# Three-layer relational graph convolution with mean aggregation over normalised node features

A Trainium2 kernel in raw Bass, and a series of changes to it. Each change is traced through the code, then its result is given.

The kernel normalises the 1250 rows of `x` in ten tiles, appends type embeddings and applies three graph layers with three relations and a root matrix each. The 40000 edges are turned into a count matrix `counts`: in 160 groups of 250 edges, TensorE multiplies one-hot rows from a ring of four slots, and VectorE adds each result into a window of 12 columns. Weights, messages and node features are split into a high and a low part, made by ScalarE and VectorE, and TensorE sums three products of the weight and feature parts, and two of the message parts with `counts`, in the PSUM tensors `pair` and `trio`. The sync queue loads inputs and weights, while GpSimd makes constants, part of the one-hot rows and the maxima across partitions. Every engine has its own program in one block, and only counting semaphores order the engines against each other.

## The inputs

The reference program's inputs, by name, type and shape:

~~~text
x: float32 [1250, 768]
src: int32 [40000]
dst: int32 [40000]
edge_type_3: int32 [40000]
node_type_3: int32 [1250]
L0_gnn_node_emb: float32 [3, 128]
L0_gnn_w_rel1: float32 [3, 896, 896]
L0_gnn_w_root1: float32 [896, 896]
L0_gnn_b1: float32 [896]
L0_gnn_w_rel2: float32 [3, 896, 768]
L0_gnn_w_root2: float32 [896, 768]
L0_gnn_b2: float32 [768]
L0_gnn_w_rel3: float32 [3, 768, 768]
L0_gnn_w_root3: float32 [768, 768]
L0_gnn_b3: float32 [768]
~~~

## The kernel

This version passes the check below. Parts that the changes do not touch are left out, as marked.

~~~python
from contextlib import ExitStack
import concourse.bass as bass
from concourse import mybir
P = 128
N = 1250
NODE_TILES = (N + P - 1) // P
FULL_ROWS = (NODE_TILES - 1) * P
LAST_ROWS = N - FULL_ROWS
IN_CH = 768
TYPE_DIM = 128
RELS = 3
MATS = RELS + 1
EDGES = 40000
K_TILES = (7, 7, 6)
T = (7, 6, 6)
LAYERS = 3
FIRST = (0, T[0], T[0] + T[1])
BLOCKS = sum(T)
CHUNKS = ((0, 417), (417, 417), (834, 416))
CHUNK = 417
BANK = 512
H0_CHUNKS = tuple((c, min(BANK, N - c)) for c in range(0, N, BANK))
SUB = 125
SUBS = 2
GROUPS = EDGES // (SUB * SUBS)
HALVES = 2
GP = GROUPS // HALVES
HE = EDGES // GP
WIN = 12
WIN_COLS = NODE_TILES * RELS * WIN
N_PAD = 1264
LAST_WIN = N_PAD - WIN
RING = 4
FAR_STEPS = 7
SCANS0 = K_TILES[0]
EARLY = 2
ROUNDS = GROUPS // RING
ROUNDS_FIRST = 3
ROUNDS_SPLIT = 2
EARLY_ROUNDS = NODE_TILES + K_TILES[0] + ROUNDS_SPLIT
TINY = 1e-30
EXPONENT = 0x7F800000
INVERSE_BITS = float(254 << 23)
TOP = 2.0 ** 14
K_BOUND = 1024.0
LN_BOUND = 27.8
EPS = 1e-5
# ... lines 48 to 50 left out
ALU = mybir.AluOpType
ACT = mybir.ActivationFunctionType
AX = mybir.AxisListType
RMAX = bass.bass_isa.ReduceOp.max
RING_CREDIT = RING
BANK_CREDIT = 2
SLOT_CREDIT = 4
STORE_CREDIT = 64
RESID_CREDIT = 32
DONE_CREDIT = 1
SRC_CREDIT = 1
SRC_B_CREDIT = 1
SCAN_INC = 2 * 16
OWN_INC = MATS * 16
OWN0 = 2
IN0 = 2 * OWN_INC
LAST = LAYERS - 1
START = (EARLY, 0, 1)
ROOT_SET = 1
def used_before(l, t):
    return OWN0 + 4 * (FIRST[l] + t) if l < LAST else OWN0 + 4 * FIRST[l] + 2 * t
def in_before(l, t):
    block = 2 * (SCAN_INC + OWN_INC)
    return IN0 + block * (FIRST[l] + t) if l < LAST else IN0 + block * FIRST[l] + 2 * OWN_INC * t
def scans(l):
    return 2 if l < LAST else 0
def w_scaled_at(l):
    return 2 + 2 * l
def m_scaled_at(l):
    return 3 + 2 * l
class Steps:
    def __init__(self, eng, semaphore):
        self.eng, self.semaphore, self.base, self.count = eng, semaphore, 0, 0
    def then(self, instruction):
        self.count += 1
        instruction.then_inc(self.semaphore, 1)
        self.eng.wait_ge(self.semaphore, self.base + self.count)
def gnn_kernel(nc, x, src, dst, edge_type, node_type, node_emb,
               w_rel1, w_root1, b1, w_rel2, w_root2, b2, w_rel3, w_root3, b3, out):
# ... lines 90 to 92 left out
    with ExitStack() as ctx:
        def sb(name, shape, dt):
            return ctx.enter_context(nc.sbuf_tensor(name, shape, dt))
        def sem(name):
            return ctx.enter_context(nc.semaphore(name))
# ... lines 98 to 125 left out
        def rows_of(k, n=1):
            return flat_a[0:GP, k * HE:(k + n) * HE]
# ... lines 128 to 164 left out
        far = flat_i[0:SUB, used + 2:used + 10]
        ring_keys = flat_i[0:SUB, used + 10:used + 10 + RING]
        gate = flat_i[0:SUB, used + 14:used + 15 + RING]
        shifts = flat_i[0:SUB, used + 20:used + 21]
        assert used + 21 <= RELS * N
        src_squares = part[0:SUB, 0:RING * P // 2].bitcast(F16).rearrange("p (s c) -> p s c", s=RING)
        resid = flat_b[:, 0:2 * NODE_TILES * P].rearrange("p (s j c) -> p s j c", s=2, j=NODE_TILES)
        pair = ctx.enter_context(nc.psum_tensor("pair", [P, 2, BANK], F32))
        trio = ctx.enter_context(nc.psum_tensor("trio", [P, 2, 3, BANK], F32))
        edges_in, x_in, small_in = sem("edges_in"), sem("x_in"), sem("small_in")
        consts_made, counts_zeroed = sem("consts_made"), sem("counts_zeroed")
        keys_made, keys_turned, keys_kept = sem("keys_made"), sem("keys_turned"), sem("keys_kept")
        rows_made, rows_kept = sem("rows_made"), sem("rows_kept")
        main_hot, src_hot, ring_keyed = sem("main_hot"), sem("src_hot"), sem("ring_keyed")
        src_squared, src_hot_b = sem("src_squared"), sem("src_hot_b")
        group_counted, group_added = sem("group_counted"), sem("group_added")
        far_hot, far_counted, far_added = sem("far_hot"), sem("far_counted"), sem("far_added")
        counts_done = sem("counts_done")
        degrees_ready, degrees_taken, inverted = sem("degrees_ready"), sem("degrees_taken"), sem("inverted")
        var_ready, std_ready, x_normed = sem("var_ready"), sem("std_ready"), sem("x_normed")
        h0_ready, h0_hi, h0_lo = sem("h0_ready"), sem("h0_hi"), sem("h0_lo")
        scan_in, scan_used = (sem("scan_in_a"), sem("scan_in_b")), sem("scan_used")
        w_in, w_hi, w_used = sem("w_in"), sem("w_hi"), sem("w_used")
        max_local, max_over_all, scales_ready = sem("max_local"), sem("max_over_all"), sem("scales_ready")
        msg_ready, msg_hi, msg_split = sem("msg_ready"), sem("msg_hi"), sem("msg_split")
        root_ready, root_taken = sem("root_ready"), sem("root_taken")
        rel_ready, rel_taken, rel_added = sem("rel_ready"), sem("rel_taken"), sem("rel_added")
        h_scaled, h_hi, block_done = sem("h_scaled"), sem("h_hi"), sem("block_done")
        resid_in, out_turned, out_added, stored = sem("resid_in"), sem("out_turned"), sem("out_added"), sem("stored")
        bias_turned = sem("bias_turned")
        dve_step, far_step = sem("dve_step"), sem("far_step")
        def own_view(l, half):
            ks = 4 if half == 0 else K_TILES[l] - 4
            return ks, w_raw[:, 0:ks * MATS * P]
        block = ctx.enter_context(nc.Block())
        @block.sync
        def _(sp):
            for a, arr in enumerate((dst, src, edge_type)):
                sp.dma_start(ed[:, a], arr.rearrange("(h p i) -> p h i", h=HALVES, p=GP)
                             ).then_inc(edges_in, 16)
            for r in range(RELS):
                sp.dma_start(type_i[r:r + 1, :], node_type.rearrange("(a n) -> a n", a=1)
                             ).then_inc(small_in, 16)
            sp.dma_start(emb, node_emb).then_inc(small_in, 16)
            for l in range(LAYERS):
                sp.dma_start(bias_rows[FIRST[l]:FIRST[l] + T[l], :],
                             bias[l].rearrange("(t p) -> t p", p=P)).then_inc(small_in, 16)
            sp.dma_start(x_sb[:, 0:NODE_TILES - 1, :],
                         x[0:FULL_ROWS, :].rearrange("(j p) c -> p j c", p=P)).then_inc(x_in, 16)
            sp.dma_start(x_sb[0:LAST_ROWS, NODE_TILES - 1, :], x[FULL_ROWS:N, :]).then_inc(x_in, 16)
            def load_scan(l, kt, half):
                cols = T[l] * P
                for q in range(2):
                    sp.dma_start(w_raw[:, q * cols:(q + 1) * cols],
                                 mats[l][2 * half + q][bass.ds(kt * P, P), :]).then_inc(w_in, 16)
            def load_own(l, t, half):
                ks, raw = own_view(l, half)
                view = raw.rearrange("p (k m e) -> p k m e", k=ks, m=MATS)
                for m in range(MATS):
                    rows = mats[l][m][half * 4 * P:(half * 4 + ks) * P, bass.ds(t * P, P)]
                    sp.dma_start(view[:, :, m, :], rows.rearrange("(k p) e -> p k e", p=P)
                                 ).then_inc(w_in, 16)
            for n in range(SCANS0):
                if n >= 2:
                    sp.wait_ge(scan_used, n - 1)
                for m in range(MATS):
                    sp.dma_start(scan_bufs[n % 2][:, m * T[0] * P:(m + 1) * T[0] * P],
                                 mats[0][m][n * P:(n + 1) * P, :]).then_inc(scan_in[n % 2], 16)
            sp.wait_ge(rows_kept, 1)
            load_own(0, 0, 0)
            sp.wait_ge(w_used, 1)
            load_own(0, 0, 1)
            def block_loads(l, t, next_l, next_t):
                before = used_before(l, t)
                for half in range(scans(l)):
                    sp.wait_ge(w_used, before + half)
                    load_scan(l + 1, t, half)
                if l == LAST:
                    slot = sp.snap(t % 2)
                    sp.wait_ge(stored, 32 * t + STORE_CREDIT - 32)
                    sp.wait_ge(resid_in, 32 * t + RESID_CREDIT)
                    for j0, nj, rows in ((0, NODE_TILES - 1, P), (NODE_TILES - 1, 1, LAST_ROWS)):
                        sp.dma_start(
                            resid[0:rows, bass.ds(slot, 1), j0:j0 + nj, :].rearrange("p s j c -> p (s j) c"),
                            x[j0 * P:j0 * P + nj * rows, bass.ds(t * P, P)].rearrange("(j p) c -> p j c", p=rows)
                        ).then_inc(resid_in, 16)
                if next_l is not None:
                    for half in range(2):
                        sp.wait_ge(w_used, before + scans(l) + half)
                        load_own(next_l, next_t, half)
            for l in range(LAYERS):
                if l == LAST:
                    sp.wait_ge(root_ready, FIRST[LAST])
                with sp.Fori(0, T[l] - 1) as t:
                    block_loads(l, t, l, t + 1)
                block_loads(l, T[l] - 1, l + 1 if l < LAST else None, 0)
        @block.gpsimd
        def _(pool):
            pool.iota(iota_i, [[1, WIN_COLS]], base=0, channel_multiplier=0).then_inc(consts_made, 1)
            pool.iota(part_id_i, [[0, 1]], base=0, channel_multiplier=1).then_inc(consts_made, 1)
            pool.memset(ident[:], 1.0).then_inc(consts_made, 1)
            pool.wait_ge(consts_made, 3)
            pool.affine_select(out=ident[:], in_=ident[:], compare_op=ALU.is_equal, fill=0.0, base=0,
                               pattern=[[-1, P]], channel_multiplier=1).then_inc(consts_made, 1)
            pool.memset(ones_h[:], 1.0).then_inc(consts_made, 1)
            pool.memset(one[:], 1.0).then_inc(consts_made, 1)
            pool.memset(counts[:, NODE_TILES // 2:], 0.0).then_inc(counts_zeroed, 1)
            def join(n):
                pool.wait_ge(max_local, n)
                pool.partition_all_reduce(over_all[:], local[:], P, RMAX).then_inc(max_over_all, 1)
            join(1)
            join(2)
            pool.wait_ge(keys_kept, 2)
            with pool.Fori(0, GROUPS // RING) as it:
                pool.wait_ge(src_hot, it * RING + SRC_CREDIT)
                pool.tensor_copy(ring_keys, keys_t[:, 1, 0, bass.ds(it * RING, RING)]).then_inc(ring_keyed, 1)
                pool.wait_ge(ring_keyed, it + 1)
                pool.tensor_tensor(gate[:, RING:RING + 1], ident[0:SUB, 0:1], ident[0:SUB, 0:1], ALU.mult)
                for slot in range(RING):
                    g = it * RING + slot
                    pool.wait_ge(group_counted, g + RING_CREDIT - RING + 1)
                    pool.tensor_tensor(gate[:, slot:slot + 1], ident[0:SUB, 0:1], ident[0:SUB, 0:1], ALU.mult)
                    pool.tensor_scalar(ring_src[0:SUB, slot, 0, :], iota_h[0:SUB, 0:P],
                                       ring_keys[:, slot:slot + 1], None, ALU.is_equal).then_inc(src_hot, 1)
            for n in range(3, 7):
                join(n)
        @block.scalar
        def _(act):
            act.wait_ge(var_ready, 1)
            nc.scalar.activation(std, var_eps, ACT.Sqrt).then_inc(std_ready, 1)
            for k in range(K_TILES[0]):
                act.wait_ge(h0_ready, k + 1)
                for c, (c0, cw) in enumerate(H0_CHUNKS):
                    last = nc.scalar.activation(h_a[:, 0, k, c0:c0 + cw], trio[:, k % 2, c, 0:cw],
                                                ACT.Relu if k < IN_CH // P else ACT.Copy)
                last.then_inc(h0_hi, 1)
            def split_w(l, t, half, in_count):
                ks, raw = own_view(l, half)
                act.wait_ge(w_in, in_count)
                nc.scalar.activation(
                    w_split[:, 4 * half:4 * half + ks, 0].rearrange("p k m e -> p k (m e)"),
                    raw.rearrange("p (k e) -> p k e", k=ks), ACT.Copy, scale=sc[:, l, W_SCALE:W_SCALE + 1]
                ).then_inc(w_hi, 1)
            def source_rows(it):
                act.wait_ge(src_hot_b, it * RING + SRC_B_CREDIT)
                for slot in range(RING):
                    g = it * RING + slot
                    nc.scalar.activation(src_squares[:, slot, :], iota_h[0:SUB, 0:P], ACT.Square, scale=-1.0,
                                         bias=keys_t[:, 1, 1, bass.ds(g, 1)]).then_inc(src_squared, 1)
                for slot in range(RING):
                    g = it * RING + slot
                    act.wait_ge(src_squared, g + 1)
                    act.wait_ge(group_counted, g + RING_CREDIT - RING + 1)
                    nc.scalar.activation(ring_src[0:SUB, slot, 1, :], src_squares[:, slot, :], ACT.Relu, scale=-1.0,
                                         bias=one[0:SUB]).then_inc(src_hot_b, 1)
            act.wait_ge(scales_ready, w_scaled_at(0))
            split_w(0, 0, 0, OWN_INC)
            for n in range(ROUNDS_FIRST):
                source_rows(n)
            split_w(0, 0, 1, IN0)
            source_rows(ROUNDS_FIRST)
            def store(t):
                act.wait_ge(out_added, t + 1)
                act.wait_ge(stored, 32 * t + STORE_CREDIT)
                slot = act.snap(t % 2)
                for j0, nj, rows in ((0, NODE_TILES - 1, P), (NODE_TILES - 1, 1, LAST_ROWS)):
                    act.dma_start(
                        out[j0 * P:j0 * P + nj * rows, bass.ds(t * P, P)].rearrange("(j p) c -> p j c", p=rows),
                        resid[0:rows, bass.ds(slot, 1), j0:j0 + nj, :].rearrange("p s j c -> p (s j) c")
                    ).then_inc(stored, 16)
            def high_message(l, g, j, bank, rows, msgs):
                act.wait_ge(msg_ready, NODE_TILES * g + j + 1)
                nc.scalar.activation(msgs[0][0:rows, bass.ds(j, 1), :].rearrange("p j e -> p (j e)"),
                                     pair[0:rows, bank, 0:RELS * P], ACT.Copy,
                                     scale=sc[0:rows, l, M_SCALE:M_SCALE + 1]).then_inc(msg_hi, 1)
            def high_messages(l, g, msgs):
                for j in range(NODE_TILES):
                    high_message(l, g, j, j % 2, P if j < NODE_TILES - 1 else LAST_ROWS, msgs)
            def take_root(l, g, to, from_set=ROOT_SET):
                act.wait_ge(root_ready, g + 1)
                for c, (c0, cw) in enumerate(CHUNKS):
                    last = nc.scalar.activation(to[:, c0:c0 + cw], trio[:, from_set, c, 0:cw], ACT.Identity,
                                                bias=bias_sb[:, bass.ds(g, 1)],
                                                scale=sc[:, l, ROOT_BACK:ROOT_BACK + 1])
                last.then_inc(root_taken, 1)
            def split_next(l, t, next_l, next_t):
                act.wait_ge(scales_ready, w_scaled_at(next_l))
                for half in range(2):
                    split_w(next_l, next_t, half, in_before(l, t) + scans(l) * SCAN_INC + (half + 1) * OWN_INC)
            def high_h(l, t, done):
                act.wait_ge(h_scaled, FIRST[l] + t + 1)
                nc.scalar.activation(h_in[l + 1][:, 0, bass.ds(t, 1), :].rearrange("p k n -> p (k n)"),
                                     done[:], ACT.Copy).then_inc(h_hi, 1)
            def act_block(l, t, next_l, next_t, stores):
                g = FIRST[l] + t
                high_messages(l, g, msgs_a)
                if stores:
                    store(t - 1)
                if l < LAST:
                    act.wait_ge(block_done, g + DONE_CREDIT)
                take_root(l, g, acc)
                if next_l is not None:
                    split_next(l, t, next_l, next_t)
                if l < LAST:
                    high_h(l, t, acc)
            for l in range(LAYERS):
                act.wait_ge(scales_ready, m_scaled_at(l))
                if l == 0:
                    for b in range(EARLY):
                        ahead = ROUNDS_FIRST + b * EARLY_ROUNDS + 1
                        with act.Fori(0, NODE_TILES // 2 - 1) as jj:
                            for bank in range(2):
                                source_rows(ahead + 2 * jj + bank)
                                high_message(0, b, 2 * jj + bank, bank, P, early_msgs[b])
                        for j in range(NODE_TILES - 2, NODE_TILES):
                            source_rows(ahead + j)
                            high_message(0, b, j, j % 2, P if j < NODE_TILES - 1 else LAST_ROWS, early_msgs[b])
                        ahead += NODE_TILES
                        with act.Fori(ahead, ahead + K_TILES[0]) as it:
                            source_rows(it)
                        ahead += K_TILES[0]
                        take_root(0, b, early_accs[b], 0)
                        if b:
                            high_h(0, b - 1, early_accs[b - 1])
                        for half in range(2):
                            split_w(0, b + 1, half, in_before(0, b) + scans(0) * SCAN_INC + (half + 1) * OWN_INC)
# ... lines 391 to 393 left out
                if l == LAST:
                    act.wait_ge(block_done, FIRST[LAST] + DONE_CREDIT)
                    act_block(l, 0, l, 1, False)
                with act.Fori(START[l], T[l] - 1) as t:
                    act_block(l, t, l, t + 1, l == LAST)
                act_block(l, T[l] - 1, l + 1 if l < LAST else None, 0, l == LAST)
            store(T[LAST] - 1)
            act.wait_ge(stored, 32 * T[LAST] + STORE_CREDIT)
        @block.vector
        def _(dve):
            steps = Steps(dve, dve_step)
            then = steps.then
            V = nc.vector
            V.memset(counts[:, 0:NODE_TILES // 2], 0.0).then_inc(counts_zeroed, 1)
            dve.wait_ge(edges_in, 48)
            d_i = ed[:, 0]
            src_f = ed[:, 1].rearrange("p h i -> p (h i)")
            rel_f = ed[:, 2].rearrange("p h i -> p (h i)")
            flat = [keys[:, a].rearrange("p h u i -> p (h u i)") for a in range(4)]
            V.tensor_scalar(src_hi, src_f, 7, None, ALU.logical_shift_right)
            V.tensor_scalar(src_lo, src_f, P - 1, None, ALU.bitwise_and)
            V.tensor_reduce(highest, d_i, AX.X, ALU.max)
            then(V.tensor_reduce(lowest, d_i, AX.X, ALU.min))
# ... lines 417 to 429 left out
            V.tensor_scalar(flat[0], key_tmp, -1.0, None, ALU.add).then_inc(keys_made, 1)
            dve.wait_ge(small_in, 16 * (RELS + 1 + LAYERS))
            dve.wait_ge(consts_made, 6)
            dve.wait_ge(bias_turned, 1)
# ... lines 434 to 438 left out
            V.tensor_reduce(local[:, 1:2], bias_sb[:], AX.X, ALU.max,
                            apply_absolute_value=True).then_inc(max_local, 1)
            def c_(l, k):
                return sc[:, l, k:k + 1]
            def scale_of(l, bound, scale, back):
                then(V.tensor_scalar(c_(l, back).bitcast(I32), c_(l, bound).bitcast(I32), EXPONENT, None,
                                     ALU.bitwise_and))
                then(V.tensor_scalar(c_(l, scale).bitcast(I32), c_(l, back).bitcast(I32), -1.0, INVERSE_BITS,
                                     ALU.mult, ALU.add))
                V.tensor_scalar(c_(l, scale), c_(l, scale), TOP, None, ALU.mult)
                return V.tensor_scalar(c_(l, back), c_(l, back), 1.0 / TOP, None, ALU.mult)
# ... lines 450 to 452 left out
            then(scale_of(0, B1, H_SCALE, H_BACK))
            then(V.tensor_tensor(c_(0, H_TOP), c_(0, B1), c_(0, H_SCALE), ALU.mult))
            V.tensor_copy(local[:, 0:1], c_(0, H_TOP)).then_inc(scales_ready, 1)
            V.tensor_scalar(hot_type, type_i, part_id[0:RELS], c_(0, H_SCALE)[0:RELS],
                            ALU.is_equal, ALU.mult).then_inc(x_normed, 1)
            def scan_first(n):
                dve.wait_ge(scan_in[n % 2], (n // 2 + 1) * MATS * 16)
                V.tensor_reduce(tile_max[:, n:n + 1], scan_bufs[n % 2], AX.X, ALU.max,
                                apply_absolute_value=True).then_inc(scan_used, 1)
            dve.wait_ge(x_in, 32)
            for j in range(NODE_TILES):
                rows = P if j < NODE_TILES - 1 else LAST_ROWS
                for s in range(2):
                    V.bn_stats(stats[0:rows, j, 6 * s:6 * s + 6], x_sb[0:rows, j, 384 * s:384 * s + 384])
            if LAST_ROWS < P:
                V.memset(mean_var[:, NODE_TILES - 1, :], 1.0)
            then(V.tensor_copy(local[:, 1:2], bias_max[:]))
            for j in range(NODE_TILES):
                rows = P if j < NODE_TILES - 1 else LAST_ROWS
                ins = V.bn_aggr(mean_var[0:rows, j, :], stats[0:rows, j, :])
            then(ins)
            V.tensor_scalar(var_eps, mean_var[:, :, 1], EPS, None, ALU.add).then_inc(var_ready, 1)
            dve.wait_ge(std_ready, 1)
            then(V.reciprocal(rstd, std))
            then(V.tensor_tensor(newton, rstd, rstd, ALU.mult))
            then(V.tensor_tensor(newton2, newton, var_eps, ALU.mult))
            then(V.tensor_scalar(newton, newton2, -0.5, 1.5, ALU.mult, ALU.add))
            then(V.tensor_tensor(newton2, newton, rstd, ALU.mult))
            then(V.tensor_scalar(rstd, newton2, c_(0, H_SCALE), None, ALU.mult))
            for j in range(NODE_TILES):
                rows = P if j < NODE_TILES - 1 else LAST_ROWS
                ins = V.tensor_scalar(x_sb[0:rows, j, :], x_sb[0:rows, j, :], mean_var[0:rows, j, 0:1],
                                      rstd[0:rows, j:j + 1], ALU.subtract, ALU.mult)
            ins.then_inc(x_normed, 1)
            scan_first(0)
            scan_first(1)
            for a in range(4):
                dve.wait_ge(keys_turned, a + 1)
                V.tensor_copy(keys_t[:, a], trio[0:SUB, a % 2, a // 2, 0:SUBS * GROUPS].rearrange(
                    "p (u g) -> p u g", u=SUBS)).then_inc(keys_kept, 1)
            dve.wait_ge(rows_made, 1)
            then(V.tensor_copy(row_f, pair[0:1, 0, 0:2 * GROUPS].rearrange("p (a g) -> p a g", a=2)))
            V.tensor_copy(row_i, row_f[:, 0, :])
            then(V.tensor_reduce(most_f, row_f[:, 1, :], AX.X, ALU.max))
            V.tensor_copy(most_i, most_f).then_inc(rows_kept, 1)
            for k in range(K_TILES[0]):
                dve.wait_ge(h0_hi, k + 1)
                for c, (c0, cw) in enumerate(H0_CHUNKS):
                    if k < IN_CH // P:
# ... lines 502 to 504 left out
                    else:
                        ins = V.tensor_tensor(h_a[:, 1, k, c0:c0 + cw], trio[:, k % 2, c, 0:cw],
                                              h_a[:, 0, k, c0:c0 + cw], ALU.subtract)
                ins.then_inc(h0_lo, 1)
                if k + 2 < SCANS0:
                    scan_first(k + 2)
            def hot_rows(g, slot):
                dve.wait_ge(group_counted, g + RING_CREDIT - RING + 1)
                for u in range(SUBS):
                    ins = V.tensor_scalar(ring_main[0:SUB, slot, u, :], iota_h[0:SUB, :],
                                          keys_t[:, 0, u, bass.ds(g, 1)], None, ALU.is_equal)
                ins.then_inc(main_hot, 1)
            def add_window(bank, first):
                view = counts[:, :, :, bass.ds(first, WIN)]
                return V.tensor_tensor(view, view, trio[:, 1, bank, 0:WIN_COLS].rearrange(
                    "p (j r d) -> p j r d", j=NODE_TILES, r=RELS), ALU.add)
            def first_of(g, groups=1):
                return nc.values_load_multi_w_load_instructions(
                    row_i[0:1, bass.ds(g, groups)], engines=(mybir.EngineType.DVE,), min_val=0, max_val=N - 1,
                    skip_runtime_bounds_check_because="minima of dst, whose values number the N nodes")[1]
            def add_group(g, bank, first):
                dve.wait_ge(group_counted, g + RING_CREDIT + 1)
                dve.wait_ge(group_added, g + BANK_CREDIT)
                add_window(bank, first).then_inc(group_added, 1)
            def scan(in_count, cols, at):
                dve.wait_ge(w_in, in_count)
                V.tensor_reduce(tile_max[:, at:at + 1] if isinstance(at, int) else tile_max[:, bass.ds(at, 1)],
                                w_raw[:, 0:2 * cols], AX.X, ALU.max,
                                apply_absolute_value=True).then_inc(w_used, 1)
            def joined(n, column, maxima):
                V.tensor_reduce(local[:, column:column + 1], maxima, AX.X, ALU.max).then_inc(max_local, 1)
                dve.wait_ge(max_over_all, n)
            def weight_scales(l, n):
                if l:
                    dve.wait_ge(w_used, used_before(l - 1, T[l - 1] - 1) + 2)
                else:
                    dve.wait_ge(scan_used, SCANS0)
                joined(n, 0, tile_max[:, 0:SCANS0 if l == 0 else 2 * K_TILES[l]])
                then(V.tensor_scalar(c_(l, W_MAX), over_all[:, 0:1], TINY, None, ALU.max))
                scale_of(l, W_MAX, W_SCALE, W_BACK).then_inc(scales_ready, 1)
            def message_scales(l):
                dve.wait_ge(scales_ready, w_scaled_at(l))
                then(V.tensor_tensor(c_(l, B1), c_(l, W_MAX), c_(l, W_SCALE), ALU.mult))
                then(V.tensor_tensor(c_(l, B1), c_(l, B1), c_(l, H_TOP), ALU.mult))
                then(V.tensor_scalar(c_(l, B1), c_(l, B1), K_BOUND, TINY, ALU.mult, ALU.max))
                then(scale_of(l, B1, M_SCALE, M_BACK))
                then(V.tensor_tensor(c_(l, ROOT_BACK), c_(l, H_BACK), c_(l, W_BACK), ALU.mult))
                ins = V.tensor_tensor(c_(l, REL_BACK), c_(l, ROOT_BACK), c_(l, M_BACK), ALU.mult)
                if l < LAST:
                    then(ins)
                    then(V.tensor_tensor(c_(l + 1, B2), c_(l, H_TOP), c_(l, H_BACK), ALU.mult))
                    then(V.tensor_tensor(c_(l + 1, B2), c_(l + 1, B2), c_(l, W_MAX), ALU.mult))
                    then(V.tensor_scalar(c_(l + 1, B2), c_(l + 1, B2), MATS * K_BOUND, bias_max[:],
                                         ALU.mult, ALU.add))
                    then(V.tensor_scalar(c_(l + 1, B2), c_(l + 1, B2), TINY, None, ALU.max))
                    ins = scale_of(l + 1, B2, H_SCALE, H_BACK)
                ins.then_inc(scales_ready, 1)
                dve.wait_ge(scales_ready, m_scaled_at(l))
            def low_w(l, half, nth_hi):
                ks, raw = own_view(l, half)
                dve.wait_ge(w_hi, nth_hi)
                to = w_split[:, 4 * half:4 * half + ks]
                V.scalar_tensor_tensor(out=to[:, :, 1].rearrange("p k m e -> p k (m e)"),
                                       in0=raw.rearrange("p (k e) -> p k e", k=ks), scalar=c_(l, W_SCALE),
                                       in1=to[:, :, 0].rearrange("p k m e -> p k (m e)"),
                                       op0=ALU.mult, op1=ALU.subtract).then_inc(w_used, 1)
            def low_message(l, g, j, bank, rows, msgs):
                dve.wait_ge(msg_hi, NODE_TILES * g + j + 1)
                hi, lo = (m[0:rows, bass.ds(j, 1), :].rearrange("p j e -> p (j e)") for m in msgs)
                V.scalar_tensor_tensor(out=lo, in0=pair[0:rows, bank, 0:RELS * P],
                                       scalar=c_(l, M_SCALE)[0:rows], in1=hi,
                                       op0=ALU.mult, op1=ALU.subtract).then_inc(msg_split, 1)
            def scan_next(l, t, half):
                scan(in_before(l, t) + (half + 1) * SCAN_INC, T[l + 1] * P, 2 * t + half)
            def count_round(it):
                firsts = first_of(it * RING, RING)
                for slot in range(RING):
                    g = it * RING + slot
                    add_group(g, slot % 2, firsts[slot])
                    hot_rows(g + RING, slot)
            weight_scales(0, 2)
            message_scales(0)
            dve.wait_ge(counts_zeroed, 2)
            dve.wait_ge(rows_kept, 1)
            for slot in range(RING):
                hot_rows(slot, slot)
            for n in range(ROUNDS_FIRST):
                count_round(n)
                if n < 2:
                    low_w(0, n, n + 1)
            for b in range(EARLY):
                base = ROUNDS_FIRST + b * EARLY_ROUNDS
                for half in range(2):
                    with dve.Fori(2 * half, 2 * half + 2) as jj:
# ... lines 599 to 615 left out
            with dve.If(most > 0):
                dve.wait_ge(group_added, GROUPS + BANK_CREDIT)
                far_steps = Steps(dve, far_step)
                with dve.Fori(0, GROUPS) as g:
                    first = first_of(g)[0]
                    with dve.Fori(1, most + 1) as s:
# ... lines 622 to 636 left out
                        for u in range(SUBS):
                            V.tensor_scalar(ring_main[0:SUB, 0, u, :], iota_h[0:SUB, :], key[:, u:u + 1],
                                            None, ALU.is_equal)
                            ins = V.tensor_scalar(ring_src[0:SUB, 0, u, :], iota_h[0:SUB, 0:P],
                                                  keys_t[:, 1, u, bass.ds(g, 1)], None, ALU.is_equal)
                        ins.then_inc(far_hot, 1)
                        dve.wait_ge(far_counted, v)
                        add_window(0, start).then_inc(far_added, 1)
                        dve.wait_ge(far_added, v)
            dve.wait_ge(group_added, GROUPS + BANK_CREDIT)
            V.memset(local[:, 1:2], 0.0).then_inc(counts_done, 1)
            for r in range(RELS):
                dve.wait_ge(degrees_ready, r + 1)
                for c, (c0, cw) in enumerate(CHUNKS):
                    ins = V.tensor_scalar(inv[:, r, c0:c0 + cw], trio[:, r % 2, c, 0:cw], 1.0, None, ALU.max)
                ins.then_inc(degrees_taken, 1)
                if r == 0:
                    dve.wait_ge(degrees_taken, 1)
# ... lines 655 to 670 left out
            def add_residual(t):
                dve.wait_ge(out_turned, t + 1)
                dve.wait_ge(resid_in, 32 * (t + 1) + RESID_CREDIT)
                slot = dve.snap(t % 2)
                for bank, (j0, nj, rows) in enumerate(((0, 4, P), (4, 4, P), (8, 1, P), (9, 1, LAST_ROWS))):
                    view = resid[0:rows, bass.ds(slot, 1), j0:j0 + nj, :].rearrange("p s j c -> p (s j c)")
                    at = (j0 % 4) * P
                    ins = V.tensor_tensor(view, view, trio[0:rows, 0, j0 // 4, at:at + nj * P], ALU.add)
                ins.then_inc(out_added, 1)
            def add_block(l, t, to, next_l, nth_hi, flip=ROOT_SET, inverts=False):
                g = FIRST[l] + t
# ... lines 682 to 697 left out
                V.tensor_tensor(h_next[:, 1, bass.ds(t, 1), :].rearrange("p k n -> p (k n)"), to[:],
                                h_next[:, 0, bass.ds(t, 1), :].rearrange("p k n -> p (k n)"),
                                ALU.subtract).then_inc(block_done, 1)
            def last_relu():
                V.tensor_scalar(acc[:], acc[:], 0.0, None, ALU.max).then_inc(h_scaled, 1)
# ... lines 703 to 731 left out
        def _(pe):
            M = nc.tensor
# ... lines 734 to 742 left out
            pe.wait_ge(consts_made, 6)
            pe.wait_ge(small_in, 16 * (RELS + 1 + LAYERS))
            M.transpose(pair[:, 1, 0:BLOCKS], bias_rows, ident[0:BLOCKS, 0:BLOCKS]).then_inc(bias_turned, 1)
            pe.wait_ge(keys_made, 1)
            for a in range(4):
                for u in range(SUBS):
                    for h in range(HALVES):
                        at = u * GROUPS + h * GP
                        last = M.transpose(trio[0:SUB, a % 2, a // 2, at:at + GP], keys[:, a, h, u, :],
                                           ident[0:GP, 0:GP])
                last.then_inc(keys_turned, 1)
            for a, col in enumerate((lowest, extra)):
                for h in range(HALVES):
                    at = a * GROUPS + h * GP
                    last = M.matmul(pair[0:1, 0, at:at + GP], col[:, h:h + 1], ident[0:GP, 0:GP],
                                    start=True, stop=True, skip_group_check=True)
            last.then_inc(rows_made, 1)
            pe.wait_ge(keys_kept, 4)
            pe.wait_ge(x_normed, 2)
            for k in range(K_TILES[0]):
                if k >= 2:
                    pe.wait_ge(h0_lo, k - 1)
                if k < IN_CH // P:
                    for j in range(NODE_TILES):
                        rows = P if j < NODE_TILES - 1 else LAST_ROWS
                        at = (j % 4) * P
                        last = M.transpose(trio[:, k % 2, j // 4, at:at + rows],
                                           x_sb[0:rows, j, k * P:(k + 1) * P], ident[0:rows, 0:rows])
# ... lines 771 to 774 left out
                last.then_inc(h0_ready, 1)
            def count(slot, bank):
                for u in range(SUBS):
                    ins = M.matmul(trio[:, 1, bank, 0:WIN_COLS], ring_src[0:SUB, slot, u, :],
                                   ring_main[0:SUB, slot, u, :], start=(u == 0), stop=(u == SUBS - 1))
                return ins
            def count_round(it, beside=()):
                for slot in range(RING):
                    g = it * RING + slot
                    pe.wait_ge(main_hot, g + 1)
                    pe.wait_ge(src_hot, g + 1 + SRC_CREDIT)
                    pe.wait_ge(src_hot_b, g + 1 + SRC_B_CREDIT)
                    pe.wait_ge(group_added, g + BANK_CREDIT - 1)
                    count(slot, slot % 2).then_inc(group_counted, 1)
                    if slot < len(beside):
                        beside[slot]()
            def messages(l, g, j, bank, rows, w_count, shares=1):
                passes = [(k, n, ph, pw) for k in range(K_TILES[l])
                          for n, (ph, pw) in enumerate(((0, 0), (0, 1), (1, 0)))]
# ... lines 794 to 806 left out
            def all_messages(l, g, w_count):
                messages(l, g, 0, 0, P, w_count)[0]()
                messages(l, g, 1, 1, P, None)[0]()
                with pe.Fori(1, NODE_TILES // 2 - 1) as jj:
                    for bank in range(2):
                        messages(l, g, 2 * jj + bank, bank, P, None)[0]()
                messages(l, g, NODE_TILES - 2, 0, P, None)[0]()
                messages(l, g, NODE_TILES - 1, 1, LAST_ROWS, None)[0]()
            def root_pass(l, k, n, first, final, to_set):
                pw, ph = ((0, 0), (0, 1), (1, 0))[n]
                for c, (c0, cw) in enumerate(CHUNKS):
                    last = M.matmul(trio[:, to_set, c, 0:cw],
                                    w_split[:, bass.ds(k, 1), pw, RELS, :].rearrange("p k e -> p (k e)"),
                                    h_in[l][:, ph, bass.ds(k, 1), c0:c0 + cw].rearrange("p k n -> p (k n)"),
                                    start=(first and n == 0), stop=(final and n == 2))
                return last
            def root_tile(l, k):
                for n in range(3):
                    last = root_pass(l, k, n, k == 0, k == K_TILES[l] - 1, ROOT_SET)
                return last
            def gather_tile(msgs, r, slot, j, rows, start, stop):
                for pm in range(2):
                    for c, (c0, cw) in enumerate(CHUNKS):
                        last = M.matmul(trio[:, slot, c, 0:cw],
                                        msgs[pm][0:rows, bass.ds(j, 1), r * P:(r + 1) * P].rearrange("p j e -> p (j e)"),
                                        counts[0:rows, bass.ds(j, 1), r, c0:c0 + cw].rearrange("p j n -> p (j n)"),
                                        start=start and pm == 0, stop=stop and pm == 1)
                return last
# ... lines 835 to 856 left out
            def turn_out(t):
                pe.wait_ge(h_scaled, FIRST[LAST] + t + 1)
                pe.wait_ge(rel_taken, 9 * (FIRST[LAST] + t + 1) + SLOT_CREDIT)
                for j in range(NODE_TILES):
                    rows = P if j < NODE_TILES - 1 else LAST_ROWS
                    at = (j % 4) * P
                    last = M.transpose(trio[0:rows, 0, j // 4, at:at + P], acc[:, j * P:j * P + rows], ident[:])
                last.then_inc(out_turned, 1)
            def pe_block(l, t):
                g = FIRST[l] + t
                all_messages(l, g, used_before(l, t))
                turn_out(t - 1)
                pe.wait_ge(rel_taken, 9 * g - 3 + SLOT_CREDIT)
                for k in range(K_TILES[l]):
                    last = root_tile(l, k)
                last.then_inc(root_ready, 1)
                pe.wait_ge(out_added, t)
                gathering(g, msgs_a)
# ... lines 875 to 905 left out
                def root_passes(k, first, final):
                    return [lambda n=n: root_pass(0, k, n, first, final, 0) for n in range(RING - 1)]
# ... lines 908 to 942 left out
_INS = ['x', 'src', 'dst', 'edge_type_3', 'node_type_3', 'L0_gnn_node_emb', 'L0_gnn_w_rel1', 'L0_gnn_w_root1',
        'L0_gnn_b1', 'L0_gnn_w_rel2', 'L0_gnn_w_root2', 'L0_gnn_b2', 'L0_gnn_w_rel3', 'L0_gnn_w_root3', 'L0_gnn_b3']
_OUTS = [((N, 768), 'float32')]
def kernel(**inputs):
# ... lines 947 to 952 left out
    for name in _INS:
        a = _np.ascontiguousarray(inputs[name])
        arrays[f"in_{name}_dram"] = a
        args.append(nc.dram_tensor(f"in_{name}_dram", a.shape, _mybir.dt.from_np(a.dtype), kind="ExternalInput").ap())
    for i, (shape, dtype) in enumerate(_OUTS):
        dt = _mybir.dt.from_np(_np.dtype(dtype))
        args.append(nc.dram_tensor(f"out_{i}_dram", shape, dt, kind="ExternalOutput").ap())
# ... lines 960 to 964 left out
~~~

## The check

Each version is built for the chip and then run in the instruction-level simulator with its race detector on. The run must end, and the outputs must be finite and agree with the reference within bounds. A version can fail by a data race (a PSUM bank conflict among them), a semaphore race, a deadlock, NaN or inf, wrong values, a read of memory that it has not written, or a refusal by the build. The simulator fills memory that was never written with NaN and refuses most reads of bytes that still belong to an earlier tile.

## Change 1, to the kernel above

This one passes the check and is taken as given; a later change starts from it.

~~~diff
--- before.py
+++ after.py
@@ -171,7 +171,7 @@
         resid = flat_b[:, 0:2 * NODE_TILES * P].rearrange("p (s j c) -> p s j c", s=2, j=NODE_TILES)
         pair = ctx.enter_context(nc.psum_tensor("pair", [P, 2, BANK], F32))
         trio = ctx.enter_context(nc.psum_tensor("trio", [P, 2, 3, BANK], F32))
-        edges_in, x_in, small_in = sem("edges_in"), sem("x_in"), sem("small_in")
+        edges_in, x_first_in, x_in, small_in = sem("edges_in"), sem("x_first_in"), sem("x_in"), sem("small_in")
         consts_made, counts_zeroed = sem("consts_made"), sem("counts_zeroed")
         keys_made, keys_turned, keys_kept = sem("keys_made"), sem("keys_turned"), sem("keys_kept")
         rows_made, rows_kept = sem("rows_made"), sem("rows_kept")
@@ -181,7 +181,7 @@
         far_hot, far_counted, far_added = sem("far_hot"), sem("far_counted"), sem("far_added")
         counts_done = sem("counts_done")
         degrees_ready, degrees_taken, inverted = sem("degrees_ready"), sem("degrees_taken"), sem("inverted")
-        var_ready, std_ready, x_normed = sem("var_ready"), sem("std_ready"), sem("x_normed")
+        var_ready, std_ready, stats_ready, x_normed = sem("var_ready"), sem("std_ready"), sem("stats_ready"), sem("x_normed")
         h0_ready, h0_hi, h0_lo = sem("h0_ready"), sem("h0_hi"), sem("h0_lo")
         scan_in, scan_used = (sem("scan_in_a"), sem("scan_in_b")), sem("scan_used")
         w_in, w_hi, w_used = sem("w_in"), sem("w_hi"), sem("w_used")
~~~

## Change 2, on top of change 1

~~~diff
--- before.py
+++ after.py
@@ -32,6 +32,9 @@
 LAST_WIN = N_PAD - WIN
 RING = 4
 FAR_STEPS = 7
+DVE_NORMS = 7
+ZEROED_FIRST = 4
+X_FIRST = 4
 SCANS0 = K_TILES[0]
 EARLY = 2
 ROUNDS = GROUPS // RING
@@ -196,6 +199,10 @@
         def own_view(l, half):
             ks = 4 if half == 0 else K_TILES[l] - 4
             return ks, w_raw[:, 0:ks * MATS * P]
+        def normalise(eng, j):
+            rows = P if j < NODE_TILES - 1 else LAST_ROWS
+            return eng.tensor_scalar(x_sb[0:rows, j, :], x_sb[0:rows, j, :], mean_var[0:rows, j, 0:1],
+                                     rstd[0:rows, j:j + 1], ALU.subtract, ALU.mult)
         block = ctx.enter_context(nc.Block())
         @block.sync
         def _(sp):
@@ -209,8 +216,10 @@
             for l in range(LAYERS):
                 sp.dma_start(bias_rows[FIRST[l]:FIRST[l] + T[l], :],
                              bias[l].rearrange("(t p) -> t p", p=P)).then_inc(small_in, 16)
-            sp.dma_start(x_sb[:, 0:NODE_TILES - 1, :],
-                         x[0:FULL_ROWS, :].rearrange("(j p) c -> p j c", p=P)).then_inc(x_in, 16)
+            sp.dma_start(x_sb[:, 0:X_FIRST, :],
+                         x[0:X_FIRST * P, :].rearrange("(j p) c -> p j c", p=P)).then_inc(x_first_in, 16)
+            sp.dma_start(x_sb[:, X_FIRST:NODE_TILES - 1, :],
+                         x[X_FIRST * P:FULL_ROWS, :].rearrange("(j p) c -> p j c", p=P)).then_inc(x_in, 16)
             sp.dma_start(x_sb[0:LAST_ROWS, NODE_TILES - 1, :], x[FULL_ROWS:N, :]).then_inc(x_in, 16)
             def load_scan(l, kt, half):
                 cols = T[l] * P
@@ -268,11 +277,15 @@
                                pattern=[[-1, P]], channel_multiplier=1).then_inc(consts_made, 1)
             pool.memset(ones_h[:], 1.0).then_inc(consts_made, 1)
             pool.memset(one[:], 1.0).then_inc(consts_made, 1)
-            pool.memset(counts[:, NODE_TILES // 2:], 0.0).then_inc(counts_zeroed, 1)
             def join(n):
                 pool.wait_ge(max_local, n)
                 pool.partition_all_reduce(over_all[:], local[:], P, RMAX).then_inc(max_over_all, 1)
             join(1)
+            pool.memset(counts[:, 0:ZEROED_FIRST], 0.0).then_inc(counts_zeroed, 1)
+            pool.wait_ge(stats_ready, 1)
+            for j in range(DVE_NORMS, NODE_TILES):
+                normalise(pool, j).then_inc(x_normed, 1)
+            pool.memset(counts[:, ZEROED_FIRST:], 0.0).then_inc(counts_zeroed, 1)
             join(2)
             pool.wait_ge(keys_kept, 2)
             with pool.Fori(0, GROUPS // RING) as it:
@@ -292,6 +305,10 @@
         def _(act):
             act.wait_ge(var_ready, 1)
             nc.scalar.activation(std, var_eps, ACT.Sqrt).then_inc(std_ready, 1)
+            for a in range(4):
+                act.wait_ge(keys_turned, a + 1)
+                nc.scalar.activation(keys_t[:, a], trio[0:SUB, a % 2, a // 2, 0:SUBS * GROUPS].rearrange(
+                    "p (u g) -> p u g", u=SUBS), ACT.Copy).then_inc(keys_kept, 1)
             for k in range(K_TILES[0]):
                 act.wait_ge(h0_ready, k + 1)
                 for c, (c0, cw) in enumerate(H0_CHUNKS):
@@ -305,7 +322,7 @@
                     w_split[:, 4 * half:4 * half + ks, 0].rearrange("p k m e -> p k (m e)"),
                     raw.rearrange("p (k e) -> p k e", k=ks), ACT.Copy, scale=sc[:, l, W_SCALE:W_SCALE + 1]
                 ).then_inc(w_hi, 1)
-            def source_rows(it):
+            def source_rows(it, between=None):
                 act.wait_ge(src_hot_b, it * RING + SRC_B_CREDIT)
                 for slot in range(RING):
                     g = it * RING + slot
@@ -313,6 +330,8 @@
                                          bias=keys_t[:, 1, 1, bass.ds(g, 1)]).then_inc(src_squared, 1)
                 for slot in range(RING):
                     g = it * RING + slot
+                    if slot == RING - 1 and between is not None:
+                        between()
                     act.wait_ge(src_squared, g + 1)
                     act.wait_ge(group_counted, g + RING_CREDIT - RING + 1)
                     nc.scalar.activation(ring_src[0:SUB, slot, 1, :], src_squares[:, slot, :], ACT.Relu, scale=-1.0,
@@ -459,8 +478,10 @@
                 dve.wait_ge(scan_in[n % 2], (n // 2 + 1) * MATS * 16)
                 V.tensor_reduce(tile_max[:, n:n + 1], scan_bufs[n % 2], AX.X, ALU.max,
                                 apply_absolute_value=True).then_inc(scan_used, 1)
-            dve.wait_ge(x_in, 32)
+            dve.wait_ge(x_first_in, 16)
             for j in range(NODE_TILES):
+                if j == X_FIRST:
+                    dve.wait_ge(x_in, 32)
                 rows = P if j < NODE_TILES - 1 else LAST_ROWS
                 for s in range(2):
                     V.bn_stats(stats[0:rows, j, 6 * s:6 * s + 6], x_sb[0:rows, j, 384 * s:384 * s + 384])
@@ -478,18 +499,12 @@
             then(V.tensor_tensor(newton2, newton, var_eps, ALU.mult))
             then(V.tensor_scalar(newton, newton2, -0.5, 1.5, ALU.mult, ALU.add))
             then(V.tensor_tensor(newton2, newton, rstd, ALU.mult))
-            then(V.tensor_scalar(rstd, newton2, c_(0, H_SCALE), None, ALU.mult))
-            for j in range(NODE_TILES):
-                rows = P if j < NODE_TILES - 1 else LAST_ROWS
-                ins = V.tensor_scalar(x_sb[0:rows, j, :], x_sb[0:rows, j, :], mean_var[0:rows, j, 0:1],
-                                      rstd[0:rows, j:j + 1], ALU.subtract, ALU.mult)
-            ins.then_inc(x_normed, 1)
+            V.tensor_scalar(rstd, newton2, c_(0, H_SCALE), None, ALU.mult).then_inc(stats_ready, 1)
+            dve.wait_ge(stats_ready, 1)
+            for j in range(DVE_NORMS):
+                normalise(V, j).then_inc(x_normed, 1)
             scan_first(0)
             scan_first(1)
-            for a in range(4):
-                dve.wait_ge(keys_turned, a + 1)
-                V.tensor_copy(keys_t[:, a], trio[0:SUB, a % 2, a // 2, 0:SUBS * GROUPS].rearrange(
-                    "p (u g) -> p u g", u=SUBS)).then_inc(keys_kept, 1)
             dve.wait_ge(rows_made, 1)
             then(V.tensor_copy(row_f, pair[0:1, 0, 0:2 * GROUPS].rearrange("p (a g) -> p a g", a=2)))
             V.tensor_copy(row_i, row_f[:, 0, :])
@@ -586,6 +601,7 @@
             message_scales(0)
             dve.wait_ge(counts_zeroed, 2)
             dve.wait_ge(rows_kept, 1)
+            dve.wait_ge(keys_kept, 4)
             for slot in range(RING):
                 hot_rows(slot, slot)
             for n in range(ROUNDS_FIRST):
@@ -758,7 +774,7 @@
                                     start=True, stop=True, skip_group_check=True)
             last.then_inc(rows_made, 1)
             pe.wait_ge(keys_kept, 4)
-            pe.wait_ge(x_normed, 2)
+            pe.wait_ge(x_normed, 1 + NODE_TILES)
             for k in range(K_TILES[0]):
                 if k >= 2:
                     pe.wait_ge(h0_lo, k - 1)
~~~

The change splits the `x_sb` load, shares the `normalise` calls between VectorE and GpSimd, moves the `keys_t` copies to ScalarE, and has GpSimd clear `counts` in two later memsets. Two things are to be checked: whether the wait for `x_normed` covers every tile of `x_sb`, and whether `counts_zeroed` at 2 means that all memsets of `counts` have finished before `add_window` adds to it.

`hot_type` adds 1 to `x_normed`, VectorE's loop over `range(DVE_NORMS)` adds 7 and GpSimd's over `range(DVE_NORMS, NODE_TILES)` adds 3. The sum is 11, and `pe.wait_ge(x_normed, 1 + NODE_TILES)` asks for 11. `x_first_in` at 16 covers tiles 0 to 3 and `x_in` at 32 the other six, each ahead of its `bn_stats`. GpSimd rewrites tiles only after `stats_ready`, which follows those reads and the write of `rstd`. TensorE reads ten finished tiles.

`counts_zeroed` collects three increments, one from VectorE's early memset and two from GpSimd, so 2 alone leaves `counts[:, ZEROED_FIRST:]` open. But `weight_scales(0, 2)` stands earlier on VectorE and waits for `max_over_all` at 2, raised by `join(2)`, which GpSimd issues after that memset. The Trainium skill's "GPSIMD Engine Reference" states that a core starts an instruction after finishing its share of the previous one, and that completion needs all eight cores. The memsets are over before `add_window`. VectorE's own memset overlaps GpSimd's two, but these stand after `join(1)`, which waits for a `max_local` that VectorE raises after its memset in its FIFO queue.

`keys_kept` gets its 4 from ScalarE, whose copies stand behind `var_ready` and `keys_turned`; VectorE and TensorE raise these ahead of their own waits for `keys_kept`.

Verdict: it passes the check.

Result: the version passed the check.

## Change 3, to the kernel above

~~~diff
--- before.py
+++ after.py
@@ -292,6 +292,10 @@
         def _(act):
             act.wait_ge(var_ready, 1)
             nc.scalar.activation(std, var_eps, ACT.Sqrt).then_inc(std_ready, 1)
+            for a in range(4):
+                act.wait_ge(keys_turned, a + 1)
+                nc.scalar.activation(keys_t[:, a], trio[0:SUB, a % 2, a // 2, 0:SUBS * GROUPS].rearrange(
+                    "p (u g) -> p u g", u=SUBS), ACT.Copy).then_inc(keys_kept, 1)
             for k in range(K_TILES[0]):
                 act.wait_ge(h0_ready, k + 1)
                 for c, (c0, cw) in enumerate(H0_CHUNKS):
~~~

The change makes ScalarE copy the four transposed key blocks from `trio` into `keys_t`, incrementing `keys_kept` each time, while VectorE's own copy loop stays. Two things are to be checked: whether the two engines' accesses to `keys_t` and to the same banks of `trio` are ordered, and whether `keys_kept` at 2 and at 4 still tells its waiters that the blocks they depend on were copied.

Both loops wait for `keys_turned` at `a + 1`, read 125 partitions of the bank `trio[:, a % 2, a // 2]` and write `keys_t[:, a]`. ScalarE enters its loop after the `Sqrt` that raises `std_ready`. VectorE's wait for `std_ready` orders it behind that `Sqrt` and nothing later; its next wait on ScalarE, for `h0_hi`, stands after its copies. ScalarE's loop waits only on TensorE. So at `a` = 0 the two reads of `trio[:, 0, 0]` are unordered, as are the two writes of `keys_t`. The Trainium skill's "PSUM — Partial Sum Buffer" forbids two engines in one bank and quadrant at once, reads included, and says colliding reads mostly return wrong data.

`keys_kept` now receives 8 increments, four per engine, so 2 and 4 no longer name blocks. ScalarE's four alone meet TensorE's wait for `keys_kept`, so TensorE can overwrite `trio` before VectorE has read it. This second fault comes later: before VectorE's first copy `keys_kept` reaches 4 through ScalarE alone, so ScalarE's read of bank `trio[:, 0, 0]` precedes any TensorE write that this copy could meet.

Verdict: it fails with a data race.

Result: the version failed with a data race.

~~~text
PsumBankConflict: PSUM bank conflict (core 0): DVE READ(trio) and the earlier Activation READ(trio) both use PSUM bank 2, partitions 0-31, and nothing orders them: the earlier instruction is Activation instruction #2 and engine DVE is only synchronized with Activation instructions through #1. Two engines may not access one 2048-byte PSUM bank within the same 32-partition quadrant at the same time, reads included and whether or not their bytes overlap (here partitions 0-124 on Activation and 0-124 on DVE): the bank is one single-ported RAM per partition and the hardware does not arbitrate. On trn2 the NEFF runs to completion and NRT reports TRAINIUM_NC_ERROR_TYPE_PSUM_COLLISION (NRT_EXEC_COMPLETED_WITH_ERR, code 1004), a colliding read can return corrupted data and a colliding Activation or DVE write is mostly dropped; measured for every pairing of a PE write, an Activation read or write and a DVE read or write in one block, clean across quadrants and across banks. Order the two with a semaphore wait, or put them on different banks. (neuron-cc's scheduler fences such pairs, in a pass concourse does not run; Tile serializes the accesses to each PSUM bank.)
[cut]
~~~

## Change 4, on top of change 2

~~~diff
--- before.py
+++ after.py
@@ -393,11 +393,11 @@
                         ahead = ROUNDS_FIRST + b * EARLY_ROUNDS + 1
                         with act.Fori(0, NODE_TILES // 2 - 1) as jj:
                             for bank in range(2):
-                                source_rows(ahead + 2 * jj + bank)
-                                high_message(0, b, 2 * jj + bank, bank, P, early_msgs[b])
+                                source_rows(ahead + 2 * jj + bank, lambda: high_message(
+                                    0, b, 2 * jj + bank, bank, P, early_msgs[b]))
                         for j in range(NODE_TILES - 2, NODE_TILES):
-                            source_rows(ahead + j)
-                            high_message(0, b, j, j % 2, P if j < NODE_TILES - 1 else LAST_ROWS, early_msgs[b])
+                            source_rows(ahead + j, lambda: high_message(
+                                0, b, j, j % 2, P if j < NODE_TILES - 1 else LAST_ROWS, early_msgs[b]))
                         ahead += NODE_TILES
                         with act.Fori(ahead, ahead + K_TILES[0]) as it:
                             source_rows(it)
@@ -423,7 +423,6 @@
             steps = Steps(dve, dve_step)
             then = steps.then
             V = nc.vector
-            V.memset(counts[:, 0:NODE_TILES // 2], 0.0).then_inc(counts_zeroed, 1)
             dve.wait_ge(edges_in, 48)
             d_i = ed[:, 0]
             src_f = ed[:, 1].rearrange("p h i -> p (h i)")
@@ -601,7 +600,6 @@
             message_scales(0)
             dve.wait_ge(counts_zeroed, 2)
             dve.wait_ge(rows_kept, 1)
-            dve.wait_ge(keys_kept, 4)
             for slot in range(RING):
                 hot_rows(slot, slot)
             for n in range(ROUNDS_FIRST):
@@ -774,7 +772,7 @@
                                     start=True, stop=True, skip_group_check=True)
             last.then_inc(rows_made, 1)
             pe.wait_ge(keys_kept, 4)
-            pe.wait_ge(x_normed, 1 + NODE_TILES)
+            pe.wait_ge(x_normed, 2)
             for k in range(K_TILES[0]):
                 if k >= 2:
                     pe.wait_ge(h0_lo, k - 1)
~~~

The change issues early `high_message` calls inside `source_rows`, drops VectorE's memset of `counts` and its wait on `keys_kept`, and lowers TensorE's `x_normed` wait to 2. Two things are to be checked: whether all of `keys_t` is written before `hot_rows` reads it, and whether `x_normed` at 2 means that `hot_type` and every tile of `x_sb` are finished before TensorE reads them.

`hot_rows` on VectorE reads `keys_t[:, 0, u, bass.ds(g, 1)]`, and ScalarE fills `keys_t` in four copies that raise `keys_kept` to 4. TensorE waits for that 4 before its first `h0_ready`, ScalarE waits for `h0_ready` before it raises `h0_hi`, and VectorE waits for `h0_hi` seven times before any `hot_rows`. This chain still covers all four blocks.

`x_normed` receives 11 increments: 1 from `hot_type`, 7 from VectorE's `normalise` of tiles 0 to 6 and 3 from GpSimd's of tiles 7 to 9. `hot_type` precedes `stats_ready`, and both engines start once `stats_ready` is 1, with no line ordering one against the other. The second increment can therefore be VectorE's or GpSimd's, so `pe.wait_ge(x_normed, 2)` does not fix the event it awaits. After either, one tile of ten is known to be finished, while TensorE's pass at `k` = 0 transposes all ten.

The moved `high_message` calls come only after these passes. On a chip, too, TensorE could read `x_sb` tiles that are still being rewritten.

Verdict: it fails with a semaphore race.

Result: the version failed with a semaphore race.

~~~text
SemaphoreRace: PE (I-4767) waits for semaphore $128 x_normed >= 2, which can be met by DVE (I-1571) (incremented it to 2) and also by Pool (I-385) (incremented it to 9), Pool (I-386) (incremented it to 10), Pool (I-387) (incremented it to 11): on hardware the wait may pass after either.
~~~
